# A change to a kernel

A Trainium2 kernel in raw Bass. Each change is traced through the code before it is run; then its result is given, and at the end why.

## The kernel

This version passes the check below. Parts that the changes do not touch are left out, as marked.

~~~python
from contextlib import ExitStack
import concourse.bass as bass
from concourse import mybir
ALU = mybir.AluOpType
ACT = mybir.ActivationFunctionType
F32 = mybir.dt.float32
BF16 = mybir.dt.bfloat16
I32 = mybir.dt.int32
U32 = mybir.dt.uint32
AX_X = mybir.AxisListType.X
EngineType = mybir.EngineType
P = 128
BIG = 1 << 20
# ... lines 14 to 20 stand in the diff
LN_EPS = 1e-5
BN_EPS = 1e-5
def ceil_div(a, b):
    return -(-a // b)
def gnn_layer(nc, x, src, dst, W_gc, b_gc, W_res, b_res, Wg, bg, w1, b1, w2, b2, gamma, beta, out):
    N, D = x.shape
    E = src.shape[0]
    X, _, H = w1.shape
    NT = ceil_div(N, P)
    LAST = N - (NT - 1) * P
    NPAD = NT * P
    CH = ceil_div(E, P)
    RJ = ceil_div(CH, P)
    CHP = RJ * P
    CL = E - (CH - 1) * P
    NB = 16
    STEPS = ceil_div(CH + NT - 1, NB) * NB
    PER = E // N
    EARLY, LATE = 6, 6
    assert PER * NT >= CH > PER * (NT - 1) + LATE + 1 and NT % 7 == 0
    KD = D // P
    KH = H // P
    AW = D + 2
    ROW = AW
    ZEROS = NT // 7 * AW
    PIECES = 16
    GROUPS = CHP // PIECES
    HI0 = 200
# ... lines 49 to 51 left out
    SW = NB // 2
    h_table = nc.dram_tensor("h_table", [NPAD, D], F32).ap()
    f_table = nc.dram_tensor("f_table", [NPAD, 1], F32).ap()
    edge_src = nc.dram_tensor("edge_src", [CHP * P, 1], I32).ap()
    edge_dst = nc.dram_tensor("edge_dst", [CHP * P, 1], I32).ap()
# ... lines 57 to 62 stand in the diff
        def sb(name, shape, dt):
            return ctx.enter_context(nc.sbuf_tensor(name, shape, dt))
        def sem(name):
            return ctx.enter_context(nc.semaphore(name))
        def row_of(v):
            return v.rearrange("(a n) -> a n", a=1)
        ps = ctx.enter_context(nc.psum_tensor("ps", [P, 8, 512], F32))
        acc = sb("acc", [P, NT * AW], F32)
        acc3 = acc[:, :].rearrange("p (t w) -> p t w", w=AW)
        ident = sb("ident", [P, P], F32)
        ones = sb("ones", [P, P], F32)
        iota_f = sb("iota_f", [P, P], F32)
        src_cols = sb("src_cols", [P, STEPS], I32)
        rel_cols = sb("rel_cols", [P, STEPS], F32)
        where = sb("where", [1, NT], I32)
        valid = sb("valid", [P, NT], F32)
        f_out = sb("f_out", [P, NT], F32)
        flag_i = sb("flag_i", [1, 1], I32)
        zeros = sb("zeros", [P, AW], F32)
        place_lo = sb("place_lo", [P, TOP_K], F32)
        y_total = sb("y_total", [P, D], F32)
        zeros_out = sem("zeros_out")
        base_out = sem("base_out")
        early_x_in = sem("early_x_in")
        early_f_in = [sem(f"early_f_in{q}") for q in range(3)]
        HOT_W = 4 * (PER + 1) // 2 * P
# ... lines 89 to 98 stand in the diff
            rows_1 = tmp("rows_1", [P, RJ], I32)
            with ExitStack() as part:
                def t2(name, shape, dt):
                    return part.enter_context(nc.sbuf_tensor(name, shape, dt))
                def sem2(name):
                    return nc.alloc_semaphore(name)
# ... lines 105 to 111 left out
                ahead = t2("ahead", [P, RJ], F32)
# ... lines 113 to 123 left out
                consts_set = sem2("consts_set")
                with nc.Block() as block:
# ... lines 126 to 195 left out
                    def _(pool):
                        nc.gpsimd.memset(ident[:, :], 0.0).then_inc(ident0, 1)
# ... lines 198 to 200 left out
                        nc.gpsimd.iota(iota_f[:, :], pattern=[[1, P]], base=0, channel_multiplier=0,
                                       allow_small_or_imprecise_dtypes=True).then_inc(consts_set, 1)
                        nc.gpsimd.iota(valid[:, :], pattern=[[P, NT]], base=0, channel_multiplier=1,
                                       allow_small_or_imprecise_dtypes=True).then_inc(consts_set, 1)
                        nc.gpsimd.iota(chunk[:, :], pattern=[[P, RJ]], base=0, channel_multiplier=1,
                                       allow_small_or_imprecise_dtypes=True).then_inc(consts_set, 1)
                        nc.gpsimd.iota(place_lo[:, :], pattern=[[1, TOP_K]], base=0, channel_multiplier=TOP_K,
                                       allow_small_or_imprecise_dtypes=True)
                        pool.wait_ge(vmax_set, 1)
                        nc.gpsimd.partition_all_reduce(vall[:, :], vmax[:, :], P,
# ... lines 211 to 217 stand in the diff
                                     skip_runtime_bounds_check_because="a comparison's result is 0 or 1")
            with nc.If(unusual != 0):
                with nc.cleanup_on_exit():
                    OFF = 7 * RJ * P // 2
                    tile_off = work[0:1, OFF:OFF + STEPS].bitcast(I32)
                    assert OFF + STEPS + NT <= TAIL
                    group_edges(nc, src, dst, edge_src, edge_dst, rows_s, rows_d, iota_f, ones, ps,
                                E=E, CH=CH, CL=CL, RJ=RJ, NT=NT)
                    first_edges(nc, rows_d, rows_1)
                    columns(True, tile_off)
                    aggregate_any(nc, h_table, m_base, base_out, rows_d, rows_1, acc, acc3, iota_f, src_cols, rel_cols, tile_off, ps,
                                  AW=AW, D=D, STEPS=STEPS, NB=NB, SW=SW, CH=CH, PER=PER)
            columns(False, None)
        with ExitStack() as stage:
            def tmp(name, shape, dt):
                return stage.enter_context(nc.sbuf_tensor(name, shape, dt))
# ... lines 234 to 238 left out
            table = tmp("table", [P, 4, (X + HELD) * (CAP // P)], F32)
            base_of = tmp("base_of", [1, X + 1 + HELD], I32)
            b1_cols = tmp("b1_cols", [P, KH, X], F32)
            w_in = [ctx.enter_context(nc.semaphore(f"w_in{u}")) for u in range(HELD)]
            def load_weights(eng, e, u):
                eng.dma_start(w1s[:, u, :, :], w1[bass.ds(e, 1), :, :].rearrange("a (k p) h -> p (a k) h", p=P)).then_inc(w_in[u], 16)
                eng.dma_start(w2s[:, u, :, :], w2[bass.ds(e, 1), :, :].rearrange("a (k p) d -> p (a k) d", p=P)).then_inc(w_in[u], 16)
# ... lines 246 to 252 stand in the diff
        kept.close()
        norms(nc, x_beta, picked, gamma, out, y_total, acc3, ones, valid, ps, N=N, D=D, NT=NT, LAST=LAST)
def group_edges(nc, src, dst, edge_src, edge_dst, rows_s, rows_d, iota_f, ones, ps, E, CH, CL, RJ, NT):
    with ExitStack() as part:
        def t2(name, shape, dt):
            return part.enter_context(nc.sbuf_tensor(name, shape, dt))
        def sem2(name):
            return nc.alloc_semaphore(name)
# ... lines 261 to 266 left out
        before = t2("before", [P, NT], F32)
# ... lines 268 to 406 left out
def first_edges(nc, rows_d, rows_1):
    with nc.Block() as block:
        @block.vector
# ... lines 410 to 423 stand in the diff
            hi_i = work[:, RJ * P:RJ * P + CH].bitcast(I32)
            lo_half = work[:, 2 * RJ * P:2 * RJ * P + GROUPS * PIECES]
            hi_b = work[:, 3 * RJ * P:3 * RJ * P + GROUPS * PIECES // 2].bitcast(BF16)
# ... lines 427 to 429 left out
        else:
            relf = t2("relf", [P, RJ, P], F32)[:, :, :]
            hi_i = relf.rearrange("p j e -> p (j e)")[:, 0:CH].bitcast(I32)
            lo_half = srcf.rearrange("p j e -> p (j e)")
            hi_b = t2("hi_b", [P, GROUPS * PIECES], BF16)
            sel = t2("sel", [P, RJ, NT], F32)
# ... lines 436 to 442 stand in the diff
        begun_at = t2("begun_at", [1, NT], F32)
        lead = t2("lead", [1, NT + 1], F32)
        none_yet = t2("none_yet", [1, NT], F32)
        slot = t2("slot", [1, NT], F32)
# ... lines 447 to 457 left out
        WHOLE = (PIECES - STAIRS) // 2
        HI_W, LO_W = 2 * PAIRS * NT, 2 * WHOLE * P
        if general:
# ... lines 461 to 467 stand in the diff
        stairs = t2("stairs", [P, 2, STAIRS, P], BF16)
# ... lines 469 to 471 left out
        got = work[:, 0:RING * (D + 1)].rearrange("p (r w) -> p r w", w=D + 1)
# ... lines 473 to 477 left out
        extra_set = sem2("extra_set")
# ... lines 479 to 490 left out
        f_out_set = sem2("f_out_set")
# ... lines 492 to 495 left out
        SHARE = ceil_div(1 << OVER, RING)
# ... lines 497 to 523 stand in the diff
                               allow_small_or_imprecise_dtypes=True)
                nc.gpsimd.iota(chunk1[:, :], pattern=[[P, RJ]], base=1, channel_multiplier=1,
                               allow_small_or_imprecise_dtypes=True)
                if general:
# ... lines 528 to 555 left out
                nc.gpsimd.tensor_scalar(slot[:, :], slot[:, :], float(RING), float(1 << PER), ALU.min, ALU.mult).then_inc(w, 1)
                pool.wait_ge(w, 5 + EARLY + LATE)
                nc.gpsimd.tensor_tensor(bits[:, 0, :], bits[:, 0, :], bits[:, 1, :], ALU.add).then_inc(w, 1)
                for k in range(2, EARLY + LATE):
                    pool.wait_ge(w, 5 + EARLY + LATE + k)
                    nc.gpsimd.tensor_tensor(bits[:, 0, :], bits[:, 0, :], bits[:, k, :], ALU.add).then_inc(w, 1)
                pool.wait_ge(w, 5 + 2 * (EARLY + LATE))
                nc.gpsimd.tensor_tensor(slot[:, :], bits[:, 0, :], slot[:, :], ALU.add).then_inc(w, 1)
                pool.wait_ge(w, 6 + 2 * (EARLY + LATE))
                nc.gpsimd.tensor_copy(where[:, :], slot[:, :])
                if not general:
                    pool.wait_ge(v, 16)
# ... lines 568 to 577 stand in the diff
                def step(ins):
# ... lines 579 to 651 left out
                def one_hots(g, k):
# ... lines 653 to 660 left out
                    nc.vector.tensor_tensor(hot_lo[:, k, :, :, :], lo, lo_values, ALU.is_equal).then_inc(hot_ready, 1)
# ... lines 662 to 670 left out
                inverse_root(nc, dve, step, v, deg, root, newton, f_out, ps[:, 6, 0:NT], rooted)
# ... lines 672 to 686 stand in the diff
                    for n in range(STAIRS):
                        mm = nc.scalar.activation(stairs[:, k, n, :], iota_f[:, :], ACT.Sign, scale=-1.0,
                                                  bias=lo_half[:, bass.ds(g * PIECES + 2 * WHOLE + n, 1)])
# ... lines 690 to 699 left out
                if not general:
                    act.wait_ge(f_turned, 1)
# ... lines 702 to 707 stand in the diff
                for j in range(RJ):
# ... lines 709 to 720 left out
                mm.then_inc(extra_set, 1)
# ... lines 722 to 762 left out
def aggregate_any(nc, h_table, m_base, base_out, rows_d, rows_1, acc, acc3, iota_f, src_cols, rel_cols, tile_off, ps, AW, D, STEPS,
                  NB, SW, CH, PER):
    with ExitStack() as part:
        def t2(name, shape, dt):
            return part.enter_context(nc.sbuf_tensor(name, shape, dt))
        def sem2(name):
            return nc.alloc_semaphore(name)
        NS = 4
        got = t2("any_got", [P, NB, AW], F32)
# ... lines 772 to 776 left out
        gathered = [sem2(f"any_gathered{k}") for k in range(NB)]
        hot_set = sem2("any_hot_set")
        summed = sem2("any_summed")
        added = sem2("any_added")
        kept = sem2("any_kept")
# ... lines 782 to 786 left out
        with nc.Block() as block:
# ... lines 788 to 804 left out
            def _(pool):
                def gather(k):
                    pool.indirect_dma_start(out=got[:, k, 0:D], out_offset=None, in_=h_table[:, :],
                                            in_offset=bass.IndirectOffsetOnAxis(ap=idx[:, k // SW, k % SW:k % SW + 1], axis=0)).then_inc(gathered[k], 16)
# ... lines 809 to 850 left out
            def _(pe):
                pe.wait_ge(ones_set, 1)
                with pe.Fori(0, TURNS) as i:
                    for k in range(NB):
                        pe.wait_ge(hot_set, i * NB + k + 1)
                        pe.wait_ge(gathered[k], 16 * (i + 1))
# ... lines 857 to 863 stand in the diff
            return part.enter_context(nc.sbuf_tensor(name, shape, dt))
        def sem2(name):
            return nc.alloc_semaphore(name)
        MW = D + 1
        FLIGHT = 24
        BANKS = 3
        HALF = (PER + 1) // 2
        HALVES = ((0, HALF), (HALF, PER))
        HOTS = 4
        LAST_OF = LATE + 1
        FIRST_OF = PER + 1 - EARLY
# ... lines 875 to 880 stand in the diff
        SET = 7
# ... lines 882 to 885 left out
        got_flat = work[:, 0:(RING + 1) * MW]
        got = got_flat.rearrange("p (r w) -> p r w", w=MW)
        hot = work[:, (RING + 1) * MW:(RING + 1) * MW + HOTS * HALF * P].rearrange("p (h c n) -> p h c n", h=HOTS, n=P)
        place_i = work[:, (RING + 1) * MW:(RING + 1) * MW + 3 * BANK].bitcast(I32).rearrange("p (k n) -> p k n", k=3)
# ... lines 890 to 895 stand in the diff
        w_res = t2("w_res", [P, KD, DX], F32)
        w_conv = t2("w_conv", [P, KD, DX], F32)
        F1, F2, F3 = 2 * KD * KD * P, 2 * KD * KD * P + 2 * KD, 2 * KD * KD * P + 2 * KD + KD * X
        spare = acc3[:, NT - ceil_div(F3, AW):NT, :].rearrange("p t w -> p (t w)")
        fold_t = spare[:, 0:F1].rearrange("p (w i o n) -> p w i o n", w=2, i=KD, o=KD)
# ... lines 901 to 911 stand in the diff
        off_graph = t2("off_graph", [P, NT], F32)
# ... lines 913 to 926 left out
        junk = t2("junk", [P, TOP_K, X], F32)
        rank = t2("rt_rank", [P, TOP_K], F32)
        rank_i = t2("rt_rank_i", [P, TOP_K], I32)
        over = t2("over", [P, TOP_K], F32)
        parts_i = t2("rt_parts_i", [P, 2, TOP_K], I32)
        parts = t2("rt_parts", [P, 2, TOP_K], F32)
# ... lines 933 to 944 stand in the diff
        lanes_set = sem2("lanes_set")
        gathered = [sem2(f"gathered{k}") for k in range(FLIGHT)]
        hot_set = sem2("agg_hot_set")
        hot_x_set = sem2("agg_hot_x_set")
        summed = sem2("summed")
# ... lines 950 to 974 left out
        picks_set = sem2("picks_set")
# ... lines 976 to 980 left out
        ranked = sem2("ranked")
        ranks_set = sem2("ranks_set")
# ... lines 983 to 991 left out
        consts_set = sem2("rt_consts_set")
# ... lines 993 to 997 left out
        def groups(n):
            return (n + GROUP - 1) // GROUP
        def halves(t):
# ... lines 1001 to 1006 stand in the diff
                sp.dma_start(w_res[:, :, 0:D], W_res.rearrange("(k p) d -> p k d", p=P)).then_inc(wr_in, 16)
                for n, b in enumerate((b_gc, b_res)):
# ... lines 1009 to 1011 left out
                sp.dma_start(gate_bias[:, :], bg.rearrange("(a d) -> a d", a=1).broadcast_to([P, X])).then_inc(wr_in, 16)
                sp.dma_start(b1_rows[:, :], b1).then_inc(wr_in, 16)
# ... lines 1014 to 1016 left out
                def load(t):
                    n = LAST if t == NT - 1 else P
                    if t >= 2:
# ... lines 1020 to 1025 stand in the diff
                def store(t):
                    sp.wait_ge(gates_set, t + 1)
                    sp.dma_start(x1_rows[t * P:(t + 1) * P, :], acc3[:, t, :]).then_inc(rows_out, 16)
                sp.dma_start(beta_b[:, :], beta.rearrange("(a d) -> a d", a=1).broadcast_to([P, D])).then_inc(beta_in, 16)
                load(0)
                load(1)
                sp.wait_ge(base_out, 16)
                load_base(0)
                load_base(1)
                for slot in range(NT + DRAIN):
                    if slot == NT:
# ... lines 1037 to 1042 stand in the diff
                        sp.wait_ge(base_in[slot // SET % 2], 16 * (slot // SET // 2 + 1))
                        load_base(slot // SET + 2)
# ... lines 1045 to 1053 left out
                sp.wait_ge(zeros_out, 16)
            @block.scalar
            def _(act):
                def mean_in(t):
                    act.wait_ge(f_in_step, F_STEPS * (t + 1))
                    nc.scalar.activation(acc3[:, t, 0:D], acc3[:, t, 0:D], ACT.Copy, scale=f_in[:, t:t + 1]).then_inc(m_set, 1)
                def keep_x1(t):
                    act.wait_ge(conv_done, t + 1)
                    nc.scalar.copy(acc3[:, t, 0:D], ps[:, 5, 0:D]).then_inc(x1_set, 1)
                def keep_turned(t):
# ... lines 1064 to 1066 left out
                    nc.scalar.copy(turned[:, :, :], ps[:, 4, 0:2 * KD * P].rearrange("p (k n) -> p k n", n=P)).then_inc(turned_kept, 1)
                def root_of(t):
                    act.wait_ge(deg_set, t + 1)
                    nc.scalar.activation(root[:, t % 2:t % 2 + 1], deg[:, t % 2:t % 2 + 1], ACT.Sqrt).then_inc(rooted, 1)
# ... lines 1071 to 1093 stand in the diff
                nc.vector.memset(got[:, RING, 0:D], 0.0).then_inc(got_set, 1)
# ... lines 1095 to 1100 left out
                def one_hots(t, h):
# ... lines 1102 to 1104 left out
                    if t >= HOTS // 2:
                        dve.wait_ge(summed, groups(PER * (t - HOTS // 2) + HALVES[h][1]))
# ... lines 1107 to 1164 left out
                def place(t):
# ... lines 1166 to 1195 left out
                    dve.wait_ge(columns_set, 2 * t + 2)
# ... lines 1197 to 1202 stand in the diff
                nc.vector.memset(y_total[:, :], 0.0).then_inc(x1_summed, 1)
                nc.vector.memset(seen[:, 0, :], 0.0).then_inc(consts_set, 1)
                nc.vector.memset(zero_row[:, :], 0.0).then_inc(consts_set, 1)
                nc.vector.memset(base_f[:, 0:1], 0.0).then_inc(consts_set, 1)
                nc.vector.memset(table[:, :, X * SLOTS:(X + HELD) * SLOTS], 0.0).then_inc(consts_set, 1)
                dve.wait_ge(consts_set, 4)
                nc.vector.memset(table[:, 1, X * SLOTS:(X + HELD) * SLOTS], float(BIG)).then_inc(consts_set, 1)
                nc.vector.tensor_scalar(off_graph[:, :], valid[:, :], -float(BIG), float(BIG), ALU.mult, ALU.add).then_inc(consts_set, 1)
                nc.vector.tensor_scalar(lane[:, :], place_lo[:, 0:1], 0.5, None, ALU.mult).then_inc(consts_set, 1)
                nc.vector.tensor_copy(ones_b[:, :], ones[:, :]).then_inc(consts_set, 1)
# ... lines 1213 to 1219 stand in the diff
                    if slot == 1:
# ... lines 1221 to 1224 left out
                        nc.vector.tensor_copy(b1_cols[:, :, :], ps[:, 4, 0:KH * X].rearrange("p (h e) -> p h e", e=X)).then_inc(b1_kept, 1)
# ... lines 1226 to 1241 left out
                    if within(slot - RANKS_LAG):
# ... lines 1243 to 1248 stand in the diff
                nc.vector.tensor_copy(turns_i[:, :], count[:, :]).then_inc(turns_set, 1)
                dve.wait_ge(turns_set, 2)
                nc.vector.tensor_scalar(turns_i[:, :], turns_i[:, :], 7, None, ALU.arith_shift_right).then_inc(turns_set, 1)
# ... lines 1252 to 1256 left out
                nc.vector.tensor_copy(base_f[:, X + 1:X + 1 + HELD], base_f[:, X:X + 1].broadcast_to([1, HELD])).then_inc(turns_set, 1)
# ... lines 1258 to 1276 left out
            def _(pe):
# ... lines 1278 to 1309 left out
                def product(t):
# ... lines 1311 to 1316 left out
                    for k in range(KD):
                        nc.tensor.matmul(ps[:, 5, 0:DX], turned[:, k, :], w_conv[:, k, :], start=(k == 0), stop=False)
                    for k in range(KD):
# ... lines 1320 to 1329 stand in the diff
                    pe.wait_ge(wr_in, 112)
                    for h in range(KH):
                        nc.tensor.transpose(ps[:, 4, h * X:(h + 1) * X], b1_rows[:, h * P:(h + 1) * P], ident[0:X, 0:X])
# ... lines 1333 to 1350 left out
                def list_places(t):
                    pe.wait_ge(listing_set, t + 1)
                    for k in range(TOP_K):
# ... lines 1354 to 1359 stand in the diff
                    f, lag = STEPS_AT[k]
                    if within(slot - lag):
# ... lines 1362 to 1368 stand in the diff
                    of = chunks(t)
                    _, w = nc.values_load_multi_w_load_instructions(
                        where[0:1, t:t + 1], engines=[EngineType.PE], min_val=0, max_val=(RING + 1 << PER) - 1,
                        skip_runtime_bounds_check_because="a bit for each chunk, then a place in the ring")
                    for k, c in enumerate(of):
# ... lines 1374 to 1379 left out
                        if k in (0, HALF):
# ... lines 1381 to 1394 stand in the diff
                            turn_weights()
# ... lines 1396 to 1401 left out
                for slot in range(NT, NT + DRAIN):
                    for k in STEPS_AT:
                        step(k, slot)
                        if k == RANKS_AT and slot == NT - 1 + RANKS_LAG:
                            pe.wait_ge(ranks_set, NT)
                            pe.wait_ge(seen_set, NT)
                            nc.tensor.matmul(ps[:, 6, X:2 * X], ones_b[:, :], seen[:, NT % 2, :], start=True, stop=True).then_inc(counted, 1)
def experts(nc, x1_rows, picked, w1s, w2s, b2s, w_in, load_weights, ident, table, base_of, b1_cols, y_total, ps, D, X, H, KD, KH, ROW, PLACES):
    with ExitStack() as part:
        def t2(name, shape, dt):
            return part.enter_context(nc.sbuf_tensor(name, shape, dt))
        def sem2(name):
            return nc.alloc_semaphore(name)
# ... lines 1415 to 1449 left out
        def bounds(engine, e, more=0):
# ... lines 1451 to 1457 left out
        def each_expert(eng, engine, before, turn, more=0):
# ... lines 1459 to 1612 left out
def norms(nc, x_beta, picked, gamma, out, y_total, acc3, ones, valid, ps, N, D, NT, LAST):
    with ExitStack() as part:
        def t2(name, shape, dt):
            return part.enter_context(nc.sbuf_tensor(name, shape, dt))
        def sem2(name):
            return nc.alloc_semaphore(name)
# ... lines 1619 to 1631 left out
        scale = t2("scale", [P, D], F32)
# ... lines 1633 to 1655 left out
        scaled = sem2("n_scaled")
# ... lines 1657 to 1869 left out
~~~

## The check

Each version is built for the chip and then run in the instruction-level simulator with its race detector on. The run must end, and the outputs must be finite and agree with the reference within bounds. A version can fail by a data race, a semaphore race, a deadlock, NaN or inf, wrong values, a read of memory that it has not written, or a refusal by the build. The simulator fills memory that was never written with NaN and refuses most reads of bytes that still belong to an earlier tile.

## Change 1, to the kernel above

~~~diff
--- before.py
+++ after.py
@@ -14,7 +14,10 @@
 CAP = 1024
 BANK = 512
 RING = 38
-READY = 30
+READY = 27
+FREE = 30
+AHEAD = 64
+AHEAD_AT = 8
 SUP = 128
 TOP_K = 2
 HELD = 4
@@ -57,6 +60,7 @@
     x1_rows = nc.dram_tensor("x1_rows", [NPAD, ROW], F32).ap()
     x_beta = nc.dram_tensor("x_beta", [NPAD, D], F32).ap()
     picked = nc.dram_tensor("picked", [NPAD * TOP_K, D], F32).ap()
+    x_ahead = nc.dram_tensor("x_ahead", [AHEAD * P, D], F32).ap()
     m_base = nc.dram_tensor("m_base", [NPAD, AW], F32).ap()
     with ExitStack() as ctx:
         ctx.enter_context(nc.allow_non_contiguous_dma(reason="short columns of indices and biases"))
@@ -89,10 +93,11 @@
         kept = ctx.enter_context(ExitStack())
         work = kept.enter_context(nc.sbuf_tensor("work", [P, (RING + 1) * (D + 1) + HOT_W], F32))
         f_edge = kept.enter_context(nc.sbuf_tensor("f_edge", [P, READY], F32))
+        f_lanes = kept.enter_context(nc.sbuf_tensor("f_lanes", [P, P], F32))
         with ExitStack() as stage:
             def tmp(name, shape, dt):
                 return stage.enter_context(nc.sbuf_tensor(name, shape, dt))
-            TAIL = READY * (D + 1)
+            TAIL = FREE * (D + 1)
             rows_s, rows_d = (work[:, TAIL + n * RJ * P:TAIL + (n + 1) * RJ * P].bitcast(I32).rearrange("p (j e) -> p j e", e=P)
                               for n in range(2))
             assert TAIL + 4 * RJ * P + 2 * P <= (RING + 1) * (D + 1) + HOT_W
@@ -211,7 +216,7 @@
                                                        bass.bass_isa.ReduceOp.max).then_inc(vall_set, 1)
             def columns(general, tile_off):
                 columns_and_degrees(nc, x, h_table, rows_s, rows_d, rows_1, acc3, ident, ones, iota_f, src_cols, rel_cols,
-                                    tile_off, where, zeros_out, base_out, f_out, f_table, work, f_edge, early_x_in, early_f_in, ps, N=N, D=D, CH=CH, CL=CL, RJ=RJ, NT=NT,
+                                    tile_off, where, zeros_out, base_out, f_out, f_table, work, f_edge, f_lanes, x_ahead, early_x_in, early_f_in, ps, N=N, D=D, CH=CH, CL=CL, RJ=RJ, NT=NT,
                                     LAST=LAST, STEPS=STEPS, AW=AW, PIECES=PIECES, GROUPS=GROUPS, HI0=HI0, PER=PER, EARLY=EARLY,
                                     LATE=LATE, general=general)
             unusual = nc.values_load(flag_i[0:1, 0:1], min_val=0, max_val=1,
@@ -246,7 +251,7 @@
                 eng.dma_start(b2s[:, u, :], b2[bass.ds(e, 1), :].broadcast_to([P, D])).then_inc(w_in[u], 16)
             with nc.cleanup_on_exit():
                 aggregate(nc, x, W_res, b_gc, b_res, W_gc, Wg, bg, b1, beta, h_table, x1_rows, x_beta, m_base, base_out, zeros_out, y_total, acc3, work, ident, ones,
-                          iota_f, place_lo, src_cols, rel_cols, where, valid, f_edge, early_x_in, early_f_in, table, base_of, b1_cols, load_weights, ps,
+                          iota_f, place_lo, src_cols, rel_cols, where, valid, f_edge, f_lanes, x_ahead, early_x_in, early_f_in, table, base_of, b1_cols, load_weights, ps,
                           N=N, D=D, X=X, H=H, KD=KD, KH=KH, AW=AW, CH=CH, PER=PER, EARLY=EARLY, LATE=LATE, NT=NT, LAST=LAST)
             experts(nc, x1_rows, picked, w1s, w2s, b2s, w_in, load_weights, ident, table, base_of, b1_cols, y_total, ps, D=D, X=X, H=H, KD=KD, KH=KH,
                     ROW=ROW, PLACES=N * TOP_K)
@@ -410,14 +415,16 @@
         def _(dve):
             nc.vector.tensor_copy(rows_1[:, :], rows_d[:, :, 0])
 def columns_and_degrees(nc, x, h_table, rows_s, rows_d, rows_1, acc3, ident, ones, iota_f, src_cols, rel_cols, tile_off,
-                        where, zeros_out, base_out, f_out, f_table, work, f_edge, early_x_in, early_f_in, ps, N, D, CH, CL, RJ, NT, LAST, STEPS, AW, PIECES, GROUPS, HI0, PER, EARLY,
+                        where, zeros_out, base_out, f_out, f_table, work, f_edge, f_lanes, x_ahead, early_x_in, early_f_in, ps, N, D, CH, CL, RJ, NT, LAST, STEPS, AW, PIECES, GROUPS, HI0, PER, EARLY,
                         LATE, general):
     with ExitStack() as part:
         def t2(name, shape, dt):
             return part.enter_context(nc.sbuf_tensor(name + "_any" * general, shape, dt))
         def sem2(name):
             return nc.alloc_semaphore(name + "_any" * general)
-        TAIL = READY * (D + 1) + 2 * RJ * P
+        STAGED = 6
+        FIRST_AHEAD = NT - 1 - AHEAD
+        TAIL = FREE * (D + 1) + 2 * RJ * P
         srcf, dstf = (work[:, TAIL + n * RJ * P:TAIL + (n + 1) * RJ * P].rearrange("p (j e) -> p j e", e=P) for n in range(2))
         if general:
             relf = work[:, 0:RJ * P].rearrange("p (j e) -> p j e", e=P)
@@ -436,7 +443,8 @@
             deg = t2("deg", [P, NT], F32)
             root = t2("root", [P, NT], F32)
             newton = t2("newton", [P, NT], F32)
-            f_rows = work[0:NT, TAIL + 2 * RJ * P:TAIL + 2 * RJ * P + P]
+            f_rows = f_lanes[0:NT, :]
+            stage = dstf.rearrange("p j e -> p (j e)")[:, 0:STAGED * D].rearrange("p (s d) -> p s d", d=D)
         first_i = t2("first_i", [P, RJ], I32)
         first_f = t2("first_f", [P, RJ], F32)
         first_x = t2("first_x", [P, RJ], F32)
@@ -461,7 +469,7 @@
             hot_hi = t2("hot_hi", [P, 2, PAIRS, NT, 2], BF16)
             hot_lo = t2("hot_lo", [P, 2, WHOLE, P, 2], BF16)
         else:
-            ROWS = READY * (D + 1)
+            ROWS = FREE * (D + 1)
             hot_hi = work[:, ROWS:ROWS + HI_W].bitcast(BF16).rearrange("p (k g n e) -> p k g n e", k=2, g=PAIRS, e=2)
             hot_lo = work[:, ROWS + HI_W:ROWS + HI_W + LO_W].bitcast(BF16).rearrange("p (k g n e) -> p k g n e", k=2, g=WHOLE, e=2)
             assert HI_W + LO_W <= 2 * RJ * P
@@ -497,27 +505,43 @@
         assert all((c * SHARE) >> OVER == c // RING for c in range(CH + 1)) and CH * SHARE < 1 << 24
         w = sem2("where_v")
         x_in = sem2("x_in")
-        scaled = sem2("scaled")
-        h_out = [sem2(f"h_out{q}") for q in range(4)]
+        scaled_by_dve = sem2("scaled_by_dve")
+        scaled_by_act = sem2("scaled_by_act")
         QT = [0, 25, 50, 75, NT]
+        QS = [0, 9, 27, 51, 75, NT]
+        h_out = [sem2(f"h_out{q}") for q in range(len(QS) - 1)]
         TB = ceil_div(RJ, 4)
+        staged_in = [sem2(f"staged_in{q}") for q in range(STAGED)]
+        staged_out = [sem2(f"staged_out{q}") for q in range(STAGED)]
         with nc.Block() as block:
             @block.sync
             def _(sp):
+                def keep_ahead(a, b):
+                    for n in range(a, b):
+                        sp.wait_ge(staged_in[n % STAGED], 16 * (n // STAGED + 1))
+                        sp.dma_start(x_ahead[n * P:(n + 1) * P, :], stage[:, n % STAGED, :]).then_inc(staged_out[n % STAGED], 16)
                 for q in range(3):
                     sp.dma_start(acc3[:, QT[q]:QT[q + 1], 0:D],
                                  x[QT[q] * P:QT[q + 1] * P, :].rearrange("(t p) d -> p t d", p=P)).then_inc(x_in, 16)
+                if not general:
+                    keep_ahead(0, 14)
                 sp.wait_ge(zeros_out, 16)
                 sp.wait_ge(base_out, 16)
                 sp.dma_start(acc3[:, QT[3]:NT - 1, 0:D],
                              x[QT[3] * P:(NT - 1) * P, :].rearrange("(t p) d -> p t d", p=P)).then_inc(x_in, 16)
                 sp.dma_start(acc3[0:LAST, NT - 1, 0:D], x[(NT - 1) * P:N, :]).then_inc(x_in, 16)
-                for q in range(4):
-                    sp.wait_ge(scaled, q + 1)
-                    sp.dma_start(h_table[QT[q] * P:QT[q + 1] * P, :].rearrange("(t p) d -> p t d", p=P),
-                                 acc3[:, QT[q]:QT[q + 1], 0:D]).then_inc(h_out[q], 16)
-                for q in range(4):
+                if not general:
+                    keep_ahead(14, AHEAD)
+                for q in range(len(QS) - 1):
+                    sp.wait_ge(scaled_by_act, ceil_div(QS[q + 1], 3))
+                    sp.wait_ge(scaled_by_dve, QS[q + 1] - ceil_div(QS[q + 1], 3))
+                    sp.dma_start(h_table[QS[q] * P:QS[q + 1] * P, :].rearrange("(t p) d -> p t d", p=P),
+                                 acc3[:, QS[q]:QS[q + 1], 0:D]).then_inc(h_out[q], 16)
+                for q in range(len(QS) - 1):
                     sp.wait_ge(h_out[q], 16)
+                if not general:
+                    for q in range(STAGED):
+                        sp.wait_ge(staged_out[q], 16 * ((AHEAD - q + STAGED - 1) // STAGED))
             @block.gpsimd
             def _(pool):
                 nc.gpsimd.iota(starts[:, :], pattern=[[P, NT]], base=0, channel_multiplier=0,
@@ -568,10 +592,17 @@
                     for c in range(READY):
                         pool.indirect_dma_start(out=got[:, c, 0:D], out_offset=None, in_=x[:, :],
                                                 in_offset=bass.IndirectOffsetOnAxis(ap=src_cols[:, c:c + 1], axis=0)).then_inc(early_x_in, 16)
+                    pool.wait_ge(extra_set, 1)
+                    for n in range(AHEAD):
+                        c = PER * (FIRST_AHEAD + n) + AHEAD_AT
+                        if n >= STAGED:
+                            pool.wait_ge(staged_out[n % STAGED], 16 * (n // STAGED))
+                        pool.indirect_dma_start(out=stage[:, n % STAGED, :], out_offset=None, in_=x[:, :],
+                                                in_offset=bass.IndirectOffsetOnAxis(ap=src_cols[:, c:c + 1], axis=0)).then_inc(staged_in[n % STAGED], 16)
                     pool.wait_ge(f_kept, 16)
                     for c in range(READY):
                         pool.indirect_dma_start(out=f_edge[:, c:c + 1], out_offset=None, in_=f_table[:, :],
-                                                in_offset=bass.IndirectOffsetOnAxis(ap=src_cols[:, c:c + 1], axis=0)).then_inc(early_f_in[c // 10], 16)
+                                                in_offset=bass.IndirectOffsetOnAxis(ap=src_cols[:, c:c + 1], axis=0)).then_inc(early_f_in[c // 9], 16)
             @block.vector
             def _(dve):
                 n = [0]
@@ -672,15 +703,14 @@
                 dve.wait_ge(v, n[0])
                 dve.sem_inc(f_out_set, 1)
                 dve.wait_ge(x_in, 80)
-                for q in range(4):
-                    t0, t1 = QT[q], QT[q + 1]
-                    nc.vector.tensor_tensor(acc3[:, t0:t1, 0:D], acc3[:, t0:t1, 0:D],
-                                            f_out[:, t0:t1].unsqueeze(2).broadcast_to([P, t1 - t0, D]),
-                                            ALU.mult).then_inc(scaled, 1)
+                for t in range(NT):
+                    if t % 3 > 0:
+                        nc.vector.tensor_scalar(acc3[:, t, 0:D], acc3[:, t, 0:D], f_out[:, t:t + 1], None,
+                                                ALU.mult).then_inc(scaled_by_dve, 1)
                 if general:
-                    for q in range(4):
+                    for q in range(len(QS) - 1):
                         dve.wait_ge(h_out[q], 16)
-                        nc.vector.memset(acc3[:, QT[q]:QT[q + 1], :], 0.0)
+                        nc.vector.memset(acc3[:, QS[q]:QS[q + 1], :], 0.0)
             @block.scalar
             def _(act):
                 def climb(g, k):
@@ -702,6 +732,10 @@
                     nc.scalar.copy(f_rows[:, :], ps[0:NT, 4, 0:P]).then_inc(f_rows_set, 1)
                     act.wait_ge(f_rows_set, 1)
                     act.dma_start(f_table.rearrange("(t p) a -> t (p a)", p=P), f_rows[:, :]).then_inc(f_kept, 16)
+                act.wait_ge(f_out_set, 1)
+                act.wait_ge(x_in, 80)
+                for t in range(0, NT, 3):
+                    nc.scalar.activation(acc3[:, t, 0:D], acc3[:, t, 0:D], ACT.Copy, scale=f_out[:, t:t + 1]).then_inc(scaled_by_act, 1)
             @block.tensor
             def _(pe):
                 pe.wait_ge(v, 5)
@@ -857,7 +891,7 @@
                         nc.tensor.matmul(ps[:, k % NS, 0:AW], hot[:, k % NS, :], got[:, k, :], start=True,
                                          stop=True).then_inc(summed, 1)
 def aggregate(nc, x, W_res, b_gc, b_res, W_gc, Wg, bg, b1, beta, h_table, x1_rows, x_beta, m_base, base_out, zeros_out, y_total, acc3, work, ident, ones, iota_f,
-              place_lo, src_cols, rel_cols, where, valid, f_edge, early_x_in, early_f_in, table, base_of, b1_cols, load_weights, ps,
+              place_lo, src_cols, rel_cols, where, valid, f_edge, f_lanes, x_ahead, early_x_in, early_f_in, table, base_of, b1_cols, load_weights, ps,
               N, D, X, H, KD, KH, AW, CH, PER, EARLY, LATE, NT, LAST):
     with ExitStack() as part:
         def t2(name, shape, dt):
@@ -875,6 +909,7 @@
         TURN_AT, FOLD_AT, RANKS_AT, PRODUCT_AT, LIST_AT = 3, 12, 13, 15, 16
         TURN_LAG, PRODUCT_LAG, RANKS_LAG, PLACE_LAG, LIST_LAG = 2, 2, 3, 4, 4
         BUSY = (TURN_AT, PRODUCT_AT, LIST_AT)
+        PICK_AT = 5
         DX = D + X
         IDLE = 1
         GROUP = 4
@@ -890,6 +925,15 @@
         wide = ps[:, 3, :]
         lanes = wide[:, 0:P]
         ps_flat = ps[:, :, :].rearrange("p b n -> p (b n)")
+        FIRST_AHEAD = NT - 1 - AHEAD
+        ahead = [PER * (FIRST_AHEAD + n) + AHEAD_AT for n in range(AHEAD)]
+        fetched = [c for c in range(READY, CH) if c not in ahead]
+        fetch_of = {c: i for i, c in enumerate(fetched)}
+        ahead_src = src_cols[:, PER * FIRST_AHEAD:PER * (FIRST_AHEAD + AHEAD)].rearrange("p (t k) -> p t k", k=PER)[:, :, AHEAD_AT]
+        ahead_f = t2("ahead_f", [P, 2, AHEAD], F32)
+        f_ahead = t2("f_ahead", [P, AHEAD], F32)
+        diag = t2("code_diag", [P, P], BF16)
+        code_hot = t2("code_hot", [P, P], F32)
         hot_x = t2("hot_x", [P, 2, P], F32)
         none = t2("none", [P, P], BF16)
         none_w = t2("none_w", [P, BANK], BF16)
@@ -901,11 +945,13 @@
         bias_t = spare[:, F1:F2].rearrange("p (o n) -> p o n", o=KD)
         w_gate = spare[:, F2:F3].rearrange("p (k e) -> p k e", k=KD)
         gate_bias = t2("gate_bias", [P, X], F32)
-        b1_rows = t2("b1_rows", [X, H], F32)
+        col_hot = t2("col_hot", [P, TOP_K, BANK], BF16)
+        b1_rows = col_hot[0:X, :, :].rearrange("p k n -> p (k n)").bitcast(F32)
         bias_rows = t2("bias_rows", [2, DX], F32)
         xt = t2("xr_x", [P, 2, D], F32)
         beta_b = t2("ag_beta_b", [P, D], F32)
         turned = t2("turned", [P, 2 * KD, P], F32)
+        ahead_i = turned[:, 0:1, :].rearrange("p a (k n) -> p (a k) n", k=2)[:, :, 0:AHEAD].bitcast(I32)
         lower_b = t2("lower_b", [P, P], BF16)
         ones_b = t2("ones_b", [P, P], BF16)
         lane = t2("lane", [P, 1], F32)
@@ -933,12 +979,19 @@
         column = t2("rt_column", [P, TOP_K], F32)
         lane_hi = t2("lane_hi", [P, TOP_K, P], BF16)
         lane_lo = t2("lane_lo", [P, TOP_K, P], BF16)
-        col_hot = t2("col_hot", [P, TOP_K, BANK], BF16)
         count = t2("rt_count", [1, X], F32)
         turns_i = t2("rt_turns_i", [1, X], I32)
         turns_f = t2("rt_turns_f", [1, X], F32)
         zero_row = t2("rt_zero_row", [1, X], F32)
         base_f = t2("base_f", [1, X + 1 + HELD], F32)
+        ahead_set = sem2("ahead_set")
+        rows_ahead_in = [sem2("rows_ahead_in0"), sem2("rows_ahead_in1")]
+        diag_set = sem2("code_diag_set")
+        spread_done = sem2("code_spread_done")
+        code_hot_set = sem2("code_hot_set")
+        f_picked = sem2("f_picked")
+        f_ahead_set = sem2("f_ahead_set")
+        ahead_scaled = sem2("ahead_scaled")
         got_set = sem2("got_set")
         early_set = sem2("early_set")
         none_set = sem2("none_set")
@@ -1001,6 +1054,8 @@
             return [(PER * t + a, min(PER * t + b, CH)) for a, b in HALVES if PER * t + a < CH]
         def within(t):
             return 0 <= t < NT
+        def among(t):
+            return FIRST_AHEAD <= t < FIRST_AHEAD + AHEAD
         with nc.Block() as block:
             @block.sync
             def _(sp):
@@ -1020,6 +1075,9 @@
                         keep_x_beta(t - 2)
                         sp.wait_ge(xb_out[t % 2], 16 * (t // 2))
                     sp.dma_start(xt[0:n, t % 2, :], x[t * P:t * P + n, :]).then_inc(xr_in[t % 2], 16)
+                def load_ahead(n):
+                    sp.wait_ge(summed, groups(ahead[n] + 1 - FLIGHT))
+                    sp.dma_start(got[:, ahead[n] % RING, 0:D], x_ahead[n * P:(n + 1) * P, :]).then_inc(rows_ahead_in[n % 2], 16)
                 def load_base(q):
                     sp.dma_start(acc3[:, q * SET:(q + 1) * SET, :], m_base[q * SET * P:(q + 1) * SET * P, :]
                                  .rearrange("(t p) w -> p t w", p=P)).then_inc(base_in[q % 2], 16)
@@ -1037,6 +1095,8 @@
                         sp.wait_ge(summed, groups(CH))
                         sp.wait_ge(extra_summed, NT - 1)
                         load_weights(sp, 0, 0)
+                    if among(slot + 1):
+                        load_ahead(slot + 1 - FIRST_AHEAD)
                     if slot >= 2 and within(slot):
                         load(slot)
                     if slot % SET == SET - 1 and slot // SET + 2 < SETS:
@@ -1071,23 +1131,31 @@
                 def odds_of(t):
                     act.wait_ge(gap_set, t + 1)
                     nc.scalar.activation(odds[:, t % 2:t % 2 + 1], gap[:, t % 2:t % 2 + 1], ACT.Exp).then_inc(odds_set, 1)
+                def scale_ahead(n):
+                    act.wait_ge(f_ahead_set, n + 1)
+                    act.wait_ge(rows_ahead_in[n % 2], 16 * (n // 2 + 1))
+                    row = got[:, ahead[n] % RING, 0:D]
+                    nc.scalar.activation(row, row, ACT.Copy, scale=f_ahead[:, n:n + 1]).then_inc(ahead_scaled, 1)
                 act.wait_ge(early_x_in, 16 * READY)
                 for c in range(READY):
-                    if c % 10 == 0:
-                        act.wait_ge(early_f_in[c // 10], 160)
+                    if c % 9 == 0:
+                        act.wait_ge(early_f_in[c // 9], 144)
                     nc.scalar.activation(got[:, c, 0:D], got[:, c, 0:D], ACT.Copy, scale=f_edge[:, c:c + 1]).then_inc(early_set, 1)
                 for slot in range(1, NT + DRAIN):
                     for lag, f in ((PRODUCT_LAG + 1, keep_x1), (TURN_LAG, keep_turned), (RANKS_LAG, odds_of), (1, root_of), (1, mean_in)):
                         if within(slot - lag):
                             f(slot - lag)
+                    if among(slot + 1):
+                        scale_ahead(slot + 1 - FIRST_AHEAD)
             @block.gpsimd
             def _(pool):
-                pool.wait_ge(got_set, 2)
                 for c in range(READY, CH):
                     if c + GROUP > RING and c % GROUP == 0:
                         pool.wait_ge(summed, groups(c + GROUP - FLIGHT))
+                    if c in ahead:
+                        continue
                     pool.indirect_dma_start(out=got[:, c % RING, 0:D], out_offset=None, in_=h_table[:, :],
-                                            in_offset=bass.IndirectOffsetOnAxis(ap=src_cols[:, c:c + 1], axis=0)).then_inc(gathered[(c - READY) % FLIGHT], 16)
+                                            in_offset=bass.IndirectOffsetOnAxis(ap=src_cols[:, c:c + 1], axis=0)).then_inc(gathered[fetch_of[c] % FLIGHT], 16)
             @block.vector
             def _(dve):
                 nc.vector.memset(got[:, :, D:MW], 1.0).then_inc(got_set, 1)
@@ -1197,6 +1265,19 @@
                     for k in range(TOP_K):
                         last = nc.vector.tensor_scalar(col_hot[:, k, :], wide, column[:, k:k + 1], None, ALU.is_equal)
                     last.then_inc(listing_set, 1)
+                def code_diag(n):
+                    if n > 0:
+                        dve.wait_ge(spread_done, n)
+                    nc.vector.tensor_scalar(diag[:, :], ident[:, :], ahead_f[:, 1, n:n + 1], None, ALU.mult).then_inc(diag_set, 1)
+                def code_hots(n):
+                    dve.wait_ge(spread_done, n + 1)
+                    if n > 0:
+                        dve.wait_ge(f_picked, n)
+                    nc.vector.tensor_scalar(code_hot[0:NT, :], ps[0:NT, 6, P:2 * P], lane[0:NT, 0:1], None, ALU.is_equal).then_inc(code_hot_set, 1)
+                def edge_factors(n):
+                    dve.wait_ge(f_picked, n + 1)
+                    nc.vector.scalar_tensor_tensor(junk[:, :, :].rearrange("p k n -> p (k n)"), iota_f[:, :], ahead_f[:, 0, n:n + 1], ps[:, 6, 2 * P:3 * P],
+                                                   ALU.is_equal, ALU.mult, accum_out=f_ahead[:, n:n + 1]).then_inc(f_ahead_set, 1)
                 one_hots(0, 0)
                 one_hots(0, 1)
                 one_hots(1, 0)
@@ -1213,7 +1294,14 @@
                 dve.wait_ge(consts_set, 8)
                 nc.vector.tensor_scalar(lower_b[:, :], iota_f[:, :], lane[:, 0:1], None, ALU.is_gt).then_inc(consts_set, 1)
                 dve.wait_ge(consts_set, 9)
+                nc.vector.tensor_scalar(ahead_i[:, 0, :], ahead_src, P - 1, None, ALU.bitwise_and)
+                nc.vector.tensor_scalar(ahead_i[:, 1, :], ahead_src, 7, None, ALU.arith_shift_right).then_inc(ahead_set, 1)
+                dve.wait_ge(ahead_set, 1)
+                nc.vector.tensor_copy(ahead_f[:, :, :], ahead_i[:, :, :]).then_inc(ahead_set, 1)
+                dve.wait_ge(ahead_set, 2)
                 for slot in range(NT + DRAIN):
+                    if among(slot + 3):
+                        code_diag(slot + 3 - FIRST_AHEAD)
                     if slot + 1 < NT:
                         one_hots(slot + 1, 1)
                         one_hot_x(slot + 1)
@@ -1243,6 +1331,10 @@
                         add_x1(slot - RANKS_LAG)
                     if within(slot - TURN_LAG):
                         add_beta(slot - TURN_LAG)
+                    if among(slot + 3):
+                        code_hots(slot + 3 - FIRST_AHEAD)
+                    if among(slot + 2):
+                        edge_factors(slot + 2 - FIRST_AHEAD)
                 dve.wait_ge(counted, 1)
                 nc.vector.tensor_scalar(count[:, :], ps[0:1, 6, X:2 * X], float(CAP), float(P - 1), ALU.min, ALU.add).then_inc(turns_set, 1)
                 dve.wait_ge(turns_set, 1)
@@ -1320,10 +1412,16 @@
                         nc.tensor.matmul(ps[:, 5, 0:DX], turned[:, KD + k, :], w_res[:, k, :], start=False, stop=False)
                     nc.tensor.matmul(ps[:, 5, 0:DX], ones[0:2, :], bias_rows[:, :], start=False, stop=True).then_inc(conv_done, 1)
                 def ranks(t):
+                    if t == 0:
+                        pe.wait_ge(consts_set, 9)
                     pe.wait_ge(route_hot_set, t + 1)
                     if t > 0:
                         pe.wait_ge(seen_set, t)
                         pe.wait_ge(ranks_set, t)
+                    if among(t + RANKS_LAG + 3):
+                        pe.wait_ge(code_hot_set, t + RANKS_LAG + 4 - FIRST_AHEAD)
+                    if among(t + RANKS_LAG + 2):
+                        pe.wait_ge(f_ahead_set, t + RANKS_LAG + 3 - FIRST_AHEAD)
                     nc.tensor.matmul(ps[:, 6, 0:X], lower_b[:, :], route_hot[:, t % 2, :], start=True, stop=False)
                     nc.tensor.matmul(ps[:, 6, 0:X], ones_b[:, :], seen[:, t % 2, :], start=False, stop=True).then_inc(ranked, 1)
                 def turn_weights():
@@ -1354,6 +1452,18 @@
                         nc.tensor.matmul(ps[:, 7, :], lane_hi[:, k, :], col_hot[:, k, :], start=False, stop=False)
                         mm = nc.tensor.matmul(ps[:, 7, :], lane_lo[:, k, :], col_hot[:, k, :], start=False, stop=(t == NT - 1 and k == TOP_K - 1))
                     mm.then_inc(listed, 1)
+                def pick_factors(n):
+                    pe.wait_ge(ranks_set, n + FIRST_AHEAD - 2 - RANKS_LAG)
+                    pe.wait_ge(code_hot_set, n + 1)
+                    if n > 0:
+                        pe.wait_ge(f_ahead_set, n)
+                    nc.tensor.matmul(ps[:, 6, 2 * P:3 * P], code_hot[0:NT, :], f_lanes[0:NT, :], start=True, stop=True).then_inc(f_picked, 1)
+                def spread_codes(n):
+                    pe.wait_ge(ranks_set, n + FIRST_AHEAD - 3 - RANKS_LAG)
+                    pe.wait_ge(diag_set, n + 1)
+                    if n > 0:
+                        pe.wait_ge(code_hot_set, n)
+                    nc.tensor.matmul(ps[0:NT, 6, P:2 * P], ones_b[:, 0:NT], diag[:, :], start=True, stop=True).then_inc(spread_done, 1)
                 STEPS_AT = {TURN_AT: (turn_in, TURN_LAG), RANKS_AT: (ranks, RANKS_LAG), PRODUCT_AT: (product, PRODUCT_LAG),
                             LIST_AT: (list_places, LIST_LAG)}
                 def step(k, slot):
@@ -1362,7 +1472,6 @@
                         f(slot - lag)
                 pe.wait_ge(none_set, 2)
                 pe.wait_ge(got_set, 2)
-                pe.wait_ge(consts_set, 9)
                 nc.tensor.matmul(ps[:, 7, :], none[:, :], none_w[:, :], start=True, stop=False)
                 begin(0)
                 for t in range(NT):
@@ -1381,14 +1490,20 @@
                             pe.wait_ge(hot_set, 2 * t + (k > 0) + 1)
                         if c < READY:
                             pe.wait_ge(early_set, c + 1)
+                        elif c in ahead:
+                            pe.wait_ge(ahead_scaled, ahead.index(c) + 1)
                         else:
-                            pe.wait_ge(gathered[(c - READY) % FLIGHT], 16 * ((c - READY) // FLIGHT + 1))
+                            pe.wait_ge(gathered[fetch_of[c] % FLIGHT], 16 * (fetch_of[c] // FLIGHT + 1))
                         mm = nc.tensor.matmul(ps_flat[:, bank(t, k, w[0])], hot[:, (2 * t + (k >= HALF)) % HOTS, k % HALF if k >= HALF else k, :],
                                               got[:, c % RING, :], start=False, stop=False)
                         if c % GROUP == GROUP - 1 or c == CH - 1:
                             mm.then_inc(summed, 1)
                         if k in STEPS_AT:
                             step(k, t)
+                        if k == PICK_AT and among(t + 2):
+                            pick_factors(t + 2 - FIRST_AHEAD)
+                        if k == PICK_AT and among(t + 3):
+                            spread_codes(t + 3 - FIRST_AHEAD)
                         if k not in BUSY:
                             idle_turns()
                         if t == 1 and k == TURN_AT:
~~~

### Trace

**Step 1. Hunks in order.**
- Constants: READY goes 30→27; FREE=30, AHEAD=64 and AHEAD_AT=8 are new.
- New DRAM `x_ahead` and SBUF `f_lanes` [P,P]. TAIL and ROWS now use FREE.
- `f_rows` moves to `f_lanes[0:NT]`. `stage` is six rows inside `dstf`.
- `scaled` splits into a DVE and an ACT semaphore. `h_out` has 5 entries over QS. `staged_in` and `staged_out` have 6 each.
- SP gains `keep_ahead`. Pool gains 64 gathers from x. `early_f_in` is indexed by c // 9.
- Scaling of `acc3` is split by t % 3.
- `aggregate` gains lists, `ahead_f`, `f_ahead`, `diag`, `code_hot`. `b1_rows` aliases `col_hot`; `ahead_i` aliases `turned`.
- Eight names of new semaphores (nine semaphores).
- SP `load_ahead`; ACT `scale_ahead`; Pool skips ahead chunks and loses `wait_ge(got_set, 2)`.
- DVE `code_diag`, `code_hots`, `edge_factors`; PE `spread_codes`, `pick_factors` in bank 6.
- PE's `consts_set` wait moves into `ranks(0)`.

**Step 2. Sizes.** `f_lanes` adds 512 B per partition; `ahead_f` 512, `f_ahead` 256, `diag` 256, `code_hot` 512. The separate `b1_rows` took H*4 bytes. The alias offers TOP_K*BANK*2 = 2048 B, so H = 512 makes it fit, and the net growth is 2048−2048 = 0. `junk` has TOP_K*X columns and must meet 128 columns of `iota_f`, so X = 64. Then ranks take columns 0:64, the count 64:128, and the new regions 128:256 and 256:384 of bank 6: disjoint, inside 512. LIST_AT = 16 as a k implies PER ≥ 17; 17 is used below. `stage` needs 6*D ≤ RJ*P. With D = 256 that is 1536, so RJ ≥ 12, which PER = 17 with NT ≥ 91 gives. D, X and H are not printed; all fit these views together.

**Step 3. Staging ring.** For n = 0..5 there is no reuse wait. At n = 6 Pool waits `staged_out[0]` ≥ 16, the store of n = 0. SP at n = 6 waits `staged_in[0]` ≥ 32. Final waits: q=0 gives 69//6 = 11 stores (0,6,..60); q=3 gives 11; q=4 gives 10. All match. Can SP and Pool block each other? SP stops after 14 for `zeros_out` and `base_out`. Pool then stalls at a staged slot, and DVE needs neither until x_in = 80, which SP issues without further waits. No printed line makes a cycle.

Is `dstf` dead when the first gather lands? Pool waits `v` 16 earlier and then `extra_set` 1, posted by PE after its loop over RJ. The last readers of `dstf` and the writers of later `src_cols` columns are left out, so nothing is concluded against it.

**Step 4. Split scaling.** QS[1] = 9: ACT tiles 0,3,6 make 3 = ceil(9/3); DVE has 6 = 9−3. At 27: 9 and 18. At NT the formulas count every tile. ACT waits `f_out_set` and x_in 80 (five loads); DVE had waited `v` and x_in. The tiles are disjoint. The `h_out` loops use len(QS)−1 everywhere, also in the general branch's memsets.

**Step 5. READY = 27.** Three semaphores take 9 gathers each, and 9*16 is 144 on each, as ACT waits. Slots 27..29 were filled early and now come from the Pool in `aggregate`. The removed `got_set` wait covered memsets of column D and of row RING; gathers write 0:D of slots 0..37, so bytes are disjoint, and PE keeps its own `got_set` 2 wait.

**Step 6. Pool ring and FLIGHT semaphores.** The wait stands before `continue`, so an ahead chunk with c % 4 == 0 still waits. At c = 36 it waits groups(16); chunks 38, 39 overwrite slots 0, 1, safe. `fetch_of` i and i+24 are at least 24 chunks apart. First reuse is c = 51; at c = 48 the wait covers chunks below 28, so chunk 27 is consumed. In general, with c0 the aligned chunk, c−24 ≤ c0−21 < c0−20. Two DMAs never share a semaphore in flight.

**Step 7. `load_ahead`.** For chunk c it waits groups(c−23); it overwrites chunk c−38, already summed, with the same minimum margin as the Pool's (c0−20 ≥ c−23). n and n+2 share `rows_ahead_in`: the wait for n+2 covers chunks below c+11, so row n was scaled and consumed. ACT waits 16*(n//2+1), scales in place, posts `ahead_scaled`, and PE waits index+1. Boundary chunks have k < 7 or ≥ 12, apart from k = 8.

**Step 8. Bank 6: does PE write while DVE reads?** At slot s PE runs pick(s+2) and then spread(s+3) at k = 5. Once `f_picked` fires, DVE could read columns 256:384 while the spread matmul writes the same bank. In DVE's order, though, `code_hots(s+3)` comes first and waits `spread_done`, so `edge_factors(s+2)` starts after both matmuls. The first slot has only the spread and the last only the pick. `ranks` at k = 13 waits `code_hot_set` and `f_ahead_set`: for t = s−3 the values are s+4−FIRST_AHEAD and s+3−FIRST_AHEAD, n+1 in each case. Pick and spread wait `ranks_set` ≥ s−3, hence the reader of the last ranks (tile s−4) is done. Start flags clear the bank's bits, as the Trainium skill's page on PSUM (Partial Sum Buffer) states, but no bank 6 group is open across another.

**Step 9. Deadlock over slots.** PE slot s, k = 5 needs place(s−4), which DVE runs in slot s after ranks from PE slot s−1. PE k = 13 needs the end of DVE slot s; place has lag 4, so DVE does not need ranks(s−3) first. ACT's `scale_ahead(s+1)` needs DVE slot s−1 and SP's row; SP needs PE near k = 4 of slot s, where turn_in needs only ACT slot s−1 and SP's load of the x row two slots earlier. Whether a one-hot refill waiting for k = 8 precedes place in DVE's slot stands in left-out lines; printed ones close no cycle.

**Step 10. Values and reuse.** `diag` holds src>>7 below 128, exact in bf16. `ones_b` spreads it to NT partitions; `lane` equals the partition number (place_lo * 0.5). The pick yields f_lanes[hi, :], and iota == lo selects one. Each operation has at most one PSUM input. `diag` and `code_hot` rewrites wait `spread_done` and `f_picked`. `junk` is fenced by `f_picked` before and by `ranks`' `f_ahead_set` wait after. `ahead_i` is read before `ahead_set` 2, prior to the DVE slots that feed ACT's first write of `turned`. `col_hot` is rewritten at slot 4, after DVE copied the turned b1 at slot 1. `ones_b` and `lower_b` are first used in ranks(0), now behind `consts_set` 9; spread comes much later.

**Step 11. Weighing.** No printed line gives a fault. The riskiest new access is `edge_factors` reading bank 6 right behind the pick, closed by `dve.wait_ge(spread_done, n + 1)` running earlier in the same slot. Remaining doubt: the unseen readers of `dstf`, the semaphore total, and DVE's hidden slot order. The forecast is a pass.

Verdict before the run: it passes the check (chance of passing: 73 in 100).

### Result

The version passed the check.

## Why change 1 passed

A near version failed with a data race:

~~~text
PsumBankConflict: PSUM bank conflict (core 0): DVE READ(ps) and the earlier PE WRITE(ps) both use PSUM bank 6, partitions 0-31, and nothing orders them: the earlier instruction is PE instruction #3190 and engine DVE is only synchronized with PE instructions through #3178.
Prior Instruction I-24156 :  PE Matmult wait:S[code_diag_set]>=1 out=[dt.float32@ps_set+3200:[[4096, 98], [1, 128]]] in=[dt.bfloat16@code_diag_set:[[128, 128], [1, 128]], dt.bfloat16@ones_b_set:[[128, 128], [1, 98]]] start_tensor_calc=True stop_tensor_calc=True tile_size=(128, 128) tile_position=(0, 0)  update:S[code_spread_done]++1
[cut]
~~~

From that version to this one:

~~~diff
--- before.py
+++ after.py
@@ -1419,4 +1419,8 @@
                         pe.wait_ge(seen_set, t)
                         pe.wait_ge(ranks_set, t)
+                    if among(t + RANKS_LAG + 3):
+                        pe.wait_ge(code_hot_set, t + RANKS_LAG + 4 - FIRST_AHEAD)
+                    if among(t + RANKS_LAG + 2):
+                        pe.wait_ge(f_ahead_set, t + RANKS_LAG + 3 - FIRST_AHEAD)
                     nc.tensor.matmul(ps[:, 6, 0:X], lower_b[:, :], route_hot[:, t % 2, :], start=True, stop=False)
                     nc.tensor.matmul(ps[:, 6, 0:X], ones_b[:, :], seen[:, t % 2, :], start=False, stop=True).then_inc(ranked, 1)
@@ -1450,4 +1454,5 @@
                     mm.then_inc(listed, 1)
                 def pick_factors(n):
+                    pe.wait_ge(ranks_set, n + FIRST_AHEAD - 2 - RANKS_LAG)
                     pe.wait_ge(code_hot_set, n + 1)
                     if n > 0:
@@ -1455,4 +1460,5 @@
                     nc.tensor.matmul(ps[:, 6, 2 * P:3 * P], code_hot[0:NT, :], f_lanes[0:NT, :], start=True, stop=True).then_inc(f_picked, 1)
                 def spread_codes(n):
+                    pe.wait_ge(ranks_set, n + FIRST_AHEAD - 3 - RANKS_LAG)
                     pe.wait_ge(diag_set, n + 1)
                     if n > 0:
~~~

The easiest place to break is PSUM bank 6. It now holds the ranks, `ps[0:NT, 6, P:2 * P]` and `ps[:, 6, 2 * P:3 * P]`, written by PE and read by DVE. The columns are disjoint, but the Trainium skill's PSUM page says two engines on one bank × quadrant collide even at disjoint columns.

The near version's message names PE's first spread: it waits `code_diag_set` ≥ 1 and writes at offset 3200 = 6*512 + 128, over 98 partitions, so NT = 98 and FIRST_AHEAD = 33. That spread runs in slot 30 with n = 0. The DVE read is likely that of the ranks of tile 26, issued by PE in slot 29; the message does not name it.

`pe.wait_ge(ranks_set, n + FIRST_AHEAD - 3 - RANKS_LAG)` now asks for 27, so tiles 0 to 26 are read before the spread writes. `pick_factors` gets the same guard. In the other direction `ranks` waits `code_hot_set` and `f_ahead_set` at n+1 before it writes.

The remaining overlap, the spread against `edge_factors`, is closed by DVE's order: `code_hots(slot + 3 - FIRST_AHEAD)` waits `spread_done` first.

On a chip. No chip run of this version is shown, and a pass in the simulator leaves that open.

The trace in hindsight. The forecast was right. Step 8 decided it: it closes both directions with the waits that the near version lacked. Step 11 instead ranks `edge_factors` "right behind the pick" as riskiest; the near run broke at the first spread, likely against the ranks read.

Step 2 is false: "the net growth is 2048−2048 = 0". `f_edge` also shrinks from 30 to 27 columns, so these items come to −12 B per partition.

Step 9 rested on left-out lines for "needs place(s−4)" and "turn_in needs only ACT slot s−1"; step 2 took D, X and H as fitting. The pass settles, for the checker, the doubts over `dstf`'s readers, the semaphore total and DVE's hidden slot order.

To carry over. When a change adds matmul outputs to free columns of a PSUM bank that another engine reads, check both directions for every old and new region of that bank: each PE write must be ordered after all the bank's earlier readers that share a quadrant with it, not just those of its own columns.
